# A change to a kernel

A Trainium2 kernel in Tile. Each change is traced through the code before it is run; then its result is given, and at the end why.

## The reference

~~~python
import numpy as np
import jax
import jax.numpy as jnp
def _softmax(x, axis=-1):
    return jax.nn.softmax(x, axis=axis)
def _gelu(x):
    return jax.nn.gelu(x, approximate=True)
def _silu(x):
    return jax.nn.silu(x)
def _sigmoid(x):
    return jax.nn.sigmoid(x)
def _layernorm(x, axis=-1, eps=1e-5):
    m = jnp.mean(x, axis=axis, keepdims=True)
    v = jnp.var(x, axis=axis, keepdims=True)
    return (x - m) / jnp.sqrt(v + eps)
def _scatter_add(tgt, idx, src, axis=0):
    return tgt.at[idx].add(src)
def _segment_sum(src, seg, n):
    return jax.ops.segment_sum(src, seg, n)
kernel_name = 'mk_conv_preact_d2_conv_nchw48_bc757a'
def setup_inputs(seed: int = 0):
    np.random.seed(seed)
    _w = jnp.asarray
    def _rec_inputs():
        import jax
        import jax.numpy as jnp
        _gk = jax.random.key(seed)
        x = -0.0004039 + 1 * jax.random.normal(jax.random.fold_in(_gk, 1), (32, 48, 64, 128), jnp.float32)
        return x
    x = _rec_inputs()
    def _L0_conv_setup():
        import jax, jax.numpy as jnp
        import numpy as np
        B, C, H, W = (32, 48, 64, 128)
        K = 5
        def _conv1d(x, w, b):
            y = jax.lax.conv_general_dilated(x, w, window_strides=(1,), padding=[(2, 2)], dimension_numbers=('NCH', 'OIH', 'NCH'))
            return y + b[None, :, None]
        key = jax.random.key(seed)
        ks = jax.random.split(key, 7)
        s = 0.02
        return {'x': jax.random.normal(ks[0], (B, C, H, W), dtype=jnp.float32), 'down_w': jax.random.normal(ks[1], (C, C, K), dtype=jnp.float32) * s, 'down_b': jax.random.normal(ks[2], (C,), dtype=jnp.float32) * s, 'right_w': jax.random.normal(ks[3], (C, C, K), dtype=jnp.float32) * s, 'right_b': jax.random.normal(ks[4], (C,), dtype=jnp.float32) * s, 'left_w': jax.random.normal(ks[5], (C, C, K), dtype=jnp.float32) * s, 'left_b': jax.random.normal(ks[6], (C,), dtype=jnp.float32) * s}
    _L0_conv_all = _L0_conv_setup()
    _L0_conv_in = {k: v for k, v in _L0_conv_all.items() if k in ('down_w', 'down_b', 'right_w', 'right_b', 'left_w', 'left_b', )}
    del _L0_conv_all
    def _L1_conv_setup():
        import jax, jax.numpy as jnp
        import numpy as np
        B, C, H, W = (32, 48, 64, 128)
        K = 5
        def _conv1d(x, w, b):
            y = jax.lax.conv_general_dilated(x, w, window_strides=(1,), padding=[(2, 2)], dimension_numbers=('NCH', 'OIH', 'NCH'))
            return y + b[None, :, None]
        key = jax.random.key(seed)
        ks = jax.random.split(key, 7)
        s = 0.02
        return {'x': jax.random.normal(ks[0], (B, C, H, W), dtype=jnp.float32), 'down_w': jax.random.normal(ks[1], (C, C, K), dtype=jnp.float32) * s, 'down_b': jax.random.normal(ks[2], (C,), dtype=jnp.float32) * s, 'right_w': jax.random.normal(ks[3], (C, C, K), dtype=jnp.float32) * s, 'right_b': jax.random.normal(ks[4], (C,), dtype=jnp.float32) * s, 'left_w': jax.random.normal(ks[5], (C, C, K), dtype=jnp.float32) * s, 'left_b': jax.random.normal(ks[6], (C,), dtype=jnp.float32) * s}
    _L1_conv_all = _L1_conv_setup()
    _L1_conv_in = {k: v for k, v in _L1_conv_all.items() if k in ('down_w', 'down_b', 'right_w', 'right_b', 'left_w', 'left_b', )}
    del _L1_conv_all
    return {
        "x": x,
        "L0_conv_down_w": _L0_conv_in["down_w"],
        "L0_conv_down_b": _L0_conv_in["down_b"],
        "L0_conv_right_w": _L0_conv_in["right_w"],
        "L0_conv_right_b": _L0_conv_in["right_b"],
        "L0_conv_left_w": _L0_conv_in["left_w"],
        "L0_conv_left_b": _L0_conv_in["left_b"],
        "L1_conv_down_w": _L1_conv_in["down_w"],
        "L1_conv_down_b": _L1_conv_in["down_b"],
        "L1_conv_right_w": _L1_conv_in["right_w"],
        "L1_conv_right_b": _L1_conv_in["right_b"],
        "L1_conv_left_w": _L1_conv_in["left_w"],
        "L1_conv_left_b": _L1_conv_in["left_b"],
    }
def reference(x, L0_conv_down_w, L0_conv_down_b, L0_conv_right_w, L0_conv_right_b, L0_conv_left_w, L0_conv_left_b, L1_conv_down_w, L1_conv_down_b, L1_conv_right_w, L1_conv_right_b, L1_conv_left_w, L1_conv_left_b):
    import jax
    import jax.numpy as jnp
    def _L0_conv_ref(x, down_w, down_b, right_w, right_b, left_w, left_b):
        import jax, jax.numpy as jnp
        import numpy as np
        B, C, H, W = (32, 48, 64, 128)
        K = 5
        def _conv1d(x, w, b):
            y = jax.lax.conv_general_dilated(x, w, window_strides=(1,), padding=[(2, 2)], dimension_numbers=('NCH', 'OIH', 'NCH'))
            return y + b[None, :, None]
        Bb, Cc, Hh, Ww = x.shape
        def step(w, b):
            def f(carry, inp):
                nxt = inp + _conv1d(carry, w, b)
                return (nxt, nxt)
            return f
        xs = jnp.moveaxis(x, 2, 0)
        d0 = xs[0]
        _, d_rest = jax.lax.scan(step(down_w, down_b), d0, xs[1:])
        D = jnp.concatenate([d0[None], d_rest], 0)
        seq = jnp.concatenate([D[Hh - 3::-1], D[Hh - 1:Hh]], 0)
        u0 = D[Hh - 1]
        _, u_rest = jax.lax.scan(step(down_w, down_b), u0, seq)
        U = jnp.concatenate([u0[None], u_rest], 0)[::-1]
        ws = jnp.moveaxis(jnp.moveaxis(U, 0, 2), 3, 0)
        r0 = ws[0]
        _, r_rest = jax.lax.scan(step(right_w, right_b), r0, ws[1:])
        R = jnp.concatenate([r0[None], r_rest], 0)
        l0 = R[Ww - 1]
        _, l_rest = jax.lax.scan(step(left_w, left_b), l0, R[Ww - 2::-1])
        L = jnp.concatenate([l0[None], l_rest], 0)[::-1]
        return jnp.moveaxis(L, 0, 3)
    def _L1_conv_ref(x, down_w, down_b, right_w, right_b, left_w, left_b):
        import jax, jax.numpy as jnp
        import numpy as np
        B, C, H, W = (32, 48, 64, 128)
        K = 5
        def _conv1d(x, w, b):
            y = jax.lax.conv_general_dilated(x, w, window_strides=(1,), padding=[(2, 2)], dimension_numbers=('NCH', 'OIH', 'NCH'))
            return y + b[None, :, None]
        Bb, Cc, Hh, Ww = x.shape
        def step(w, b):
            def f(carry, inp):
                nxt = inp + _conv1d(carry, w, b)
                return (nxt, nxt)
            return f
        xs = jnp.moveaxis(x, 2, 0)
        d0 = xs[0]
        _, d_rest = jax.lax.scan(step(down_w, down_b), d0, xs[1:])
        D = jnp.concatenate([d0[None], d_rest], 0)
        seq = jnp.concatenate([D[Hh - 3::-1], D[Hh - 1:Hh]], 0)
        u0 = D[Hh - 1]
        _, u_rest = jax.lax.scan(step(down_w, down_b), u0, seq)
        U = jnp.concatenate([u0[None], u_rest], 0)[::-1]
        ws = jnp.moveaxis(jnp.moveaxis(U, 0, 2), 3, 0)
        r0 = ws[0]
        _, r_rest = jax.lax.scan(step(right_w, right_b), r0, ws[1:])
        R = jnp.concatenate([r0[None], r_rest], 0)
        l0 = R[Ww - 1]
        _, l_rest = jax.lax.scan(step(left_w, left_b), l0, R[Ww - 2::-1])
        L = jnp.concatenate([l0[None], l_rest], 0)[::-1]
        return jnp.moveaxis(L, 0, 3)
    def _gn(v, G=16, eps=1e-5):
        B_, C_, H_, W_ = v.shape
        g = v.reshape(B_, G, C_ // G, H_, W_)
        m = jnp.mean(g, axis=(2, 3, 4), keepdims=True)
        s = jnp.var(g, axis=(2, 3, 4), keepdims=True)
        return ((g - m) / jnp.sqrt(s + eps)).reshape(v.shape)
    def _ln_c(v, eps=1e-6):
        m = jnp.mean(v, axis=1, keepdims=True)
        s = jnp.var(v, axis=1, keepdims=True)
        return (v - m) / jnp.sqrt(s + eps)
    def _ln_t(v, eps=1e-5):
        m = jnp.mean(v, axis=-1, keepdims=True)
        s = jnp.var(v, axis=-1, keepdims=True)
        return (v - m) / jnp.sqrt(s + eps)
    def _to_tokens(v):
        B_, C_, H_, W_ = v.shape
        return v.reshape(B_, C_, H_ * W_).transpose(0, 2, 1)
    def _from_tokens(t, like):
        B_, C_, H_, W_ = like.shape
        return t.transpose(0, 2, 1).reshape(B_, C_, H_, W_)
    x = x + _L0_conv_ref(_gn(x), L0_conv_down_w, L0_conv_down_b, L0_conv_right_w, L0_conv_right_b, L0_conv_left_w, L0_conv_left_b)
    x = x + _L1_conv_ref(_gn(x), L1_conv_down_w, L1_conv_down_b, L1_conv_right_w, L1_conv_right_b, L1_conv_left_w, L1_conv_left_b)
    return x
~~~

## The kernel

This version passes the check below.

~~~python
from contextlib import ExitStack
import concourse.bass as bass
import concourse.tile as tile
from concourse import mybir
from concourse._compat import with_exitstack
F32 = mybir.dt.float32
AF = mybir.ActivationFunctionType
ALU = mybir.AluOpType
C = 48
ODD = 64
P = ODD + C
TAPS = 5
GROUPS = 16
GN_EPS = 1e-5
G = 4
LANES = 2
NX = 3
DOWN, RIGHT, LEFT = range(3)
SIDES = (slice(0, C), slice(ODD, ODD + C))
@with_exitstack
def kernel_body(
    ctx: ExitStack,
    tc: tile.TileContext,
    x: bass.AP,
    w: bass.AP,
    bias: bass.AP,
    mask: bass.AP,
    out: bass.AP,
):
    nc = tc.nc
    B, _, H, W = x.shape
    HP, WP = H // 2, W // 2
    NCHAINS = B // G
    SEG = 512
    NSEG = HP * W // SEG
    cpool = ctx.enter_context(tc.tile_pool(name="cpool", bufs=1))
    carry_pool = ctx.enter_context(tc.tile_pool(name="carry", bufs=3))
    stat_pool = ctx.enter_context(tc.tile_pool(name="stat", bufs=3))
    dram = ctx.enter_context(tc.tile_pool(name="dram", bufs=1, space=bass.MemoryType.DRAM))
    ps_scan = ctx.enter_context(
        tc.tile_pool(name="ps_scan", bufs=3, space=bass.MemoryType.PSUM)
    )
    ps_stat = ctx.enter_context(
        tc.tile_pool(name="ps_stat", bufs=1, space=bass.MemoryType.PSUM)
    )
    w_sb = cpool.tile([P, 2, 3, 3, P], F32, tag="w_sb", name="w_sb")
    b_sb = cpool.tile([P, 2, 3], F32, tag="b_sb", name="b_sb")
    mask_sb = cpool.tile([P, P], F32, tag="mask_sb", name="mask_sb")
    xts = [cpool.tile([P, HP, W], F32, tag=f"x{i}", name=f"x{i}") for i in range(NX)]
    maps = [
        cpool.tile([P, G, WP, 2, HP], F32, tag=f"map{i}", name=f"map{i}")
        for i in range(LANES)
    ]
    lasts = [
        cpool.tile([P, G, WP], F32, tag=f"last{i}", name=f"last{i}") for i in range(LANES)
    ]
    mid = dram.tile([B, C, H, W], F32, tag="mid", name="mid")
    for i, t in enumerate(xts + maps):
        eng = nc.vector if i % 2 else nc.gpsimd
        eng.memset(t[32:64], 0.0)
    nc.scalar.dma_start(mask_sb, mask)
    nc.scalar.dma_start(b_sb, bias)
    nc.scalar.dma_start(w_sb, w)
    free_x = {"next": 0}
    def rows(ap: bass.AP, b: int, side: int) -> bass.AP:
        return ap[b].rearrange("c (q r) w -> r c q w", r=2)[side]
    def load_x(src: bass.AP, b: int) -> bass.AP:
        xt = xts[free_x["next"]]
        free_x["next"] = (free_x["next"] + 1) % NX
        for side in range(2):
            nc.sync.dma_start(xt[SIDES[side]], rows(src, b, side))
        return xt
    def store_x(dst: bass.AP, b: int, xt: bass.AP):
        for side in range(2):
            nc.sync.dma_start(rows(dst, b, side), xt[SIDES[side]])
    def add_scan(lane: int, j: int, xt: bass.AP):
        nc.gpsimd.tensor_tensor(
            xt, xt, maps[lane][:, j].rearrange("c p r q -> c q (p r)"), ALU.add
        )
    def stats(xt: bass.AP, key: str):
        def small(n, name):
            return stat_pool.tile([P, n], F32, tag=name, name=f"{name}_{key}")
        st = stat_pool.tile([P, NSEG, 6], F32, tag="st", name=f"st_{key}")
        flat = xt.rearrange("c q w -> c (q w)")
        for s in range(NSEG):
            nc.vector.bn_stats(st[:, s, :], flat[:, bass.ts(s, SEG)])
        mv = small(2, "mv")
        nc.vector.bn_aggr(mv, st.rearrange("c s k -> c (s k)"))
        ps = ps_stat.tile([P, 2], F32, tag="ps_stat", name=f"ps_stat_{key}")
        nc.tensor.matmul(ps[:, 0:1], mask_sb, mv[:, 0:1], start=True, stop=True)
        mean = small(1, "mean")
        nc.vector.tensor_copy(mean, ps[:, 0:1])
        dev = small(1, "dev")
        nc.vector.tensor_sub(dev, mv[:, 0:1], mean)
        sq = small(1, "sq")
        nc.vector.scalar_tensor_tensor(sq, dev, dev, mv[:, 1:2], ALU.mult, ALU.add)
        nc.tensor.matmul(ps[:, 1:2], mask_sb, sq, start=True, stop=True)
        var = small(1, "var")
        nc.vector.tensor_scalar(var, ps[:, 1:2], GN_EPS, None, ALU.add)
        std = small(1, "std")
        nc.scalar.activation(std, var, AF.Sqrt)
        r0 = small(1, "r0")
        nc.vector.reciprocal(r0, std)
        t0 = small(1, "t0")
        nc.vector.scalar_tensor_tensor(t0, var, r0, r0, ALU.mult, ALU.mult)
        t1 = small(1, "t1")
        nc.vector.tensor_scalar(t1, t0, -0.5, 1.5, ALU.mult, ALU.add)
        scale = small(1, "scale")
        nc.vector.tensor_mul(scale, r0, t1)
        offset = small(1, "offset")
        nc.vector.scalar_tensor_tensor(offset, mean, -1.0, scale, ALU.mult, ALU.mult)
        return scale, offset
    def normalize(lane: int, j: int, xt: bass.AP, scale: bass.AP, offset: bass.AP):
        view = xt.rearrange("c q (p r) -> c p r q", r=2)
        for hs in range(2):
            hsl = SIDES[hs]
            nc.scalar.activation(
                maps[lane][SIDES[0], j, :, hs, :],
                view[hsl, :, 0, :],
                AF.Identity,
                bias=offset[hsl],
                scale=scale[hsl],
            )
            nc.gpsimd.tensor_scalar(
                maps[lane][SIDES[1], j, :, hs, :],
                view[hsl, :, 1, :],
                scale[hsl],
                offset[hsl],
                ALU.mult,
                ALU.add,
            )
    def step(lane: int, layer: int, way: int, key: str, prev, inp, dst):
        n = prev.shape[2]
        ps = ps_scan.tile([P, G, n], F32, tag=f"ps{lane}", name=f"ps_{key}")
        wt = w_sb[:, layer, way]
        nc.tensor.matmul(ps, wt[:, 1], prev, start=True, stop=False)
        nc.tensor.matmul(
            ps[:, :, 1:n], wt[:, 0], prev[:, :, 0 : n - 1], start=False, stop=False
        )
        nc.tensor.matmul(
            ps[:, :, 0 : n - 1], wt[:, 2], prev[:, :, 1:n], start=False, stop=True
        )
        nc.vector.scalar_tensor_tensor(
            dst, ps, b_sb[:, layer, way : way + 1], inp, ALU.add, ALU.add
        )
    def place(lane: int, h: int, carry: bass.AP):
        q, hs = divmod(h, 2)
        for ws in range(2):
            nc.scalar.copy(maps[lane][SIDES[hs], :, :, ws, q], carry[SIDES[ws]])
    def scan(lane: int, layer: int, key: str, early):
        m, last = maps[lane], lasts[lane]
        def row(h):
            return m[:, :, :, h % 2, h // 2]
        def col(v):
            return m[:, :, v // 2, v % 2, :]
        for h in range(1, H):
            dst = row(h) if h < H - 1 else last
            step(lane, layer, DOWN, f"{key}d{h}", row(h - 1), row(h), dst)
            yield
        place(lane, H - 1, last)
        prev = last
        for h in range(H - 2, -1, -1):
            carry = carry_pool.tile(
                [P, G, WP], F32, tag=f"carry{lane}", name=f"carry_{key}u{h}"
            )
            inp = row(h - 1) if h else last
            step(lane, layer, DOWN, f"{key}u{h}", prev, inp, carry)
            place(lane, h, carry)
            prev = carry
            yield
        for v in range(1, W):
            step(lane, layer, RIGHT, f"{key}r{v}", col(v - 1), col(v), col(v))
            yield
        for v in range(W - 2, -1, -1):
            if v == 24:
                early()
            step(lane, layer, LEFT, f"{key}l{v}", col(v + 1), col(v), col(v))
            yield
    def run_lane(lane: int):
        m = maps[lane]
        chains = list(range(lane, NCHAINS, LANES))
        for ci, chain in enumerate(chains):
            b0 = chain * G
            if ci == 0:
                for j in range(G):
                    xt = load_x(x, b0 + j)
                    normalize(lane, j, xt, *stats(xt, f"{chain}a{j}"))
                    yield
            for layer in range(2):
                src = x if layer == 0 else mid
                loaded = []
                def early():
                    loaded.extend(load_x(src, b0 + j) for j in range(NX - 1))
                yield from scan(lane, layer, f"{chain}L{layer}", early)
                for j in range(G):
                    xt = loaded[j]
                    add_scan(lane, j, xt)
                    if layer == 0:
                        store_x(mid, b0 + j, xt)
                        yield
                        if len(loaded) < G:
                            loaded.append(load_x(src, b0 + len(loaded)))
                        yield
                        normalize(lane, j, xt, *stats(xt, f"{chain}b{j}"))
                        yield
                    else:
                        store_x(out, b0 + j, xt)
                        yield
                        if ci + 1 < len(chains):
                            nxt = load_x(x, chains[ci + 1] * G + j)
                            yield
                        if len(loaded) < G:
                            loaded.append(load_x(src, b0 + len(loaded)))
                        yield
                        if ci + 1 < len(chains):
                            normalize(
                                lane, j, nxt, *stats(nxt, f"{chains[ci + 1]}a{j}")
                            )
                            yield
    lanes = [run_lane(i) for i in range(LANES)]
    stagger = (2 * H + 2 * W) // LANES
    live = [True] * LANES
    tick = 0
    while any(live):
        for i in range(LANES):
            if live[i] and tick >= i * stagger:
                live[i] = next(lanes[i], "end") != "end"
        tick += 1
_WAYS = ("down", "right", "left")
def _weights(np, inputs):
    w = np.zeros((P, 2, 3, 3, P), np.float32)
    b = np.zeros((P, 2, 3), np.float32)
    for layer in range(2):
        for way, name in enumerate(_WAYS):
            taps = np.asarray(inputs[f"L{layer}_conv_{name}_w"]).transpose(2, 1, 0)
            bias = np.asarray(inputs[f"L{layer}_conv_{name}_b"])
            for so in range(2):
                b[SIDES[so], layer, way] = bias
                for si in range(2):
                    for d in range(3):
                        k = 2 * (d - 1) + si - so + TAPS // 2
                        if 0 <= k < TAPS:
                            w[SIDES[si], layer, way, d, SIDES[so]] = taps[k]
    return w, b
def _group_mask(np):
    group = np.full(P, -1)
    for s in SIDES:
        group[s] = np.arange(C) // (C // GROUPS)
    same = (group[:, None] == group[None, :]) & (group[:, None] >= 0)
    return np.where(same, np.float32(GROUPS / (2 * C)), np.float32(0))
def kernel(**inputs):
    import numpy as np
    import concourse.bacc as bacc
    from concourse.bass_utils import run_bass_kernel_spmd
    x = np.ascontiguousarray(inputs["x"])
    w, b = _weights(np, inputs)
    arrays = {"in_x": x, "in_w": w, "in_b": b, "in_mask": _group_mask(np)}
    nc = bacc.Bacc("TRN2", target_bir_lowering=False, num_devices=1)
    args = [
        nc.dram_tensor(name, a.shape, mybir.dt.from_np(a.dtype), kind="ExternalInput").ap()
        for name, a in arrays.items()
    ]
    args.append(nc.dram_tensor("out_0", x.shape, F32, kind="ExternalOutput").ap())
    with tile.TileContext(nc) as tc:
        kernel_body(tc, *args)
    r = run_bass_kernel_spmd(nc, [arrays], core_ids=[0])
    return r.results[0]["out_0"]
~~~

## The check

Each version is built for the chip and then run in the instruction-level simulator with its race detector on. The run must end, and the outputs must be finite and agree with the reference within bounds. A version can fail by a data race, a semaphore race, a deadlock, NaN or inf, wrong values, a read of memory that it has not written, or a refusal by the build. The simulator fills memory that was never written with NaN and refuses most reads of bytes that still belong to an earlier tile. Tile gives a tile its slot at its first write; tiles of one tag take their slots in the order in which the code first writes them, while other ready work may be reordered; a deadlock over slots is found when the kernel is built.

## Change 1, to the kernel above

~~~diff
--- before.py
+++ after.py
@@ -218,14 +218,8 @@
                             )
                             yield
     lanes = [run_lane(i) for i in range(LANES)]
-    stagger = (2 * H + 2 * W) // LANES
-    live = [True] * LANES
-    tick = 0
-    while any(live):
-        for i in range(LANES):
-            if live[i] and tick >= i * stagger:
-                live[i] = next(lanes[i], "end") != "end"
-        tick += 1
+    while lanes:
+        lanes = [lane for lane in lanes if next(lane, "end") != "end"]
 _WAYS = ("down", "right", "left")
 def _weights(np, inputs):
     w = np.zeros((P, 2, 3, 3, P), np.float32)
~~~

### Trace

1. There is one hunk, at the end of `kernel_body`. It drops `stagger`, `live` and `tick`, and drives both generators from the first round with `lanes = [lane for lane in lanes if next(lane, "end") != "end"]`. No shape, tag, index or instruction is altered. What moves is the order in which the two lanes' instructions are written. State shared by the lanes: the three `xts` tiles with `free_x`, the tags of `stat_pool`, the one `ps_stat` slot, and `mid`. Per lane: `maps`, `lasts`, `carry{lane}`, `ps{lane}`.

2. Does the new loop end and run every lane? B=32 and G=4 give NCHAINS=8, so each lane has chains 0,2,4,6 or 1,3,5,7. A generator that returns yields "end" and is dropped. Both lanes have identical yield counts. The list empties, so the driver itself is sound.

3. The old offset was (2·64+2·128)//2 = 192 rounds. A scan yields 63+63+127+127 = 380 times. Lane 1 was thus about half a scan behind lane 0, which separated the phases that use `xts`. Now both lanes are in the same phase in every round, lane 0 first.

4. First rounds: each lane does `xt = load_x(x, b0 + j)` and `normalize(lane, j, xt, *stats(...))` before its yield. Lane 0 j=0 takes x0, lane 1 j=0 takes x1, lane 0 j=1 takes x2, lane 1 j=1 takes x0. Is x0 still needed then? Lane 0's normalize of x0 was written earlier in the same stretch, so the reload comes after its last reader and Tile orders it behind those reads. Eight loads leave `free_x["next"]` = 8 mod 3 = 2.

5. Scan rounds: `step` and `place` touch only per-lane tiles. PSUM has two tags of three bufs plus one `ps_stat` slot. A tile [112,4,n] of fp32 is at most 4·32·4 = 512 bytes (both n = WP = 64 and n = HP = 32 must be looked at: 64 gives 1024 bytes), so one bank each, seven of eight banks. Nothing grows here.

6. Both lanes reach `if v == 24: early()` in the same round. `early` does `loaded.extend(load_x(src, b0 + j) for j in range(NX - 1))`, two loads per lane. Do four loads fit three tiles before any is consumed? Lane 0 takes x2 (image 0) and x0 (image 1). Lane 1, later in that round, takes x1 (image 4) and x2 (image 5). The next index is 0. The first reader of lane 0's x2 is `add_scan(lane, j, xt)`, which comes only after the rest of the scan, some 25 rounds on. So x2 is overwritten before it is read.

7. Could Tile hold the second load until lane 0 has read x2? The `xts` are single tiles made once in `cpool`; a load is simply another write to the same tile. Dependencies follow written order, so the later load waits for the earlier load and lane 0's `add_scan` waits for the later load. There is order, hence no race, but the content is image 5.

8. Consequence: lane 0 j=0 executes `xt = loaded[0]`, x2 becomes image 5 plus the scan of image 0, and `store_x(mid, b0 + j, xt)` writes it to `mid[0]`. The same tile then feeds `stats` and `normalize`. Furthermore, one round later `loaded.append(load_x(src, b0 + len(loaded)))` puts image 2 into x0, while image 1 in x0 has not been added yet, so j=1 is wrong too. The error carries through layer 1 to `out`.

9. Other failures that might precede it: `stats` has no yield inside, so its tags and `ps_stat` are written, used and released in one stretch; no slot cycle arises. Loads of `mid` in layer 1 follow the same lane's stores of those images, all written before. Every tile read has been written, with partitions 48–63 zeroed by `t[32:64]`. The wrong images are ordinary normal data, added and normalised with an epsilon, so values stay finite.

10. Weighing: the build should go through, all accesses are ordered, and the run should end. The certain fault is the x2 overwrite in step 6, present on every schedule because it is fixed by the written order. An image of independent random values in place of the right one is far outside any bounds. Forecast: finite wrong values.

Verdict before the run: it gives wrong values (chance of passing: 3 in 100).

### Result

The version gave wrong values.

~~~text
output 0 (32, 48, 64, 128): relative error 1.027e+00 (under 2e-2 is asked for); farthest at (24, 34, 63, 55): -12.490327835083008 for 10.967466354370117
~~~

## Trying a fix

Step 6 found it, with step 8's drain: output 0's relative error 1.027e+00 against 2e-2 is a foreign image in a tile. A repair must leave each lane one live tile at each reload, in `early` and both drain branches; three tiles then suffice without more SBUF.

~~~diff
--- before.py
+++ after.py
@@ -191,5 +191,5 @@
                 loaded = []
                 def early():
-                    loaded.extend(load_x(src, b0 + j) for j in range(NX - 1))
+                    loaded.extend(load_x(src, b0 + j) for j in range(NX - LANES))
                 yield from scan(lane, layer, f"{chain}L{layer}", early)
                 for j in range(G):
@@ -201,5 +201,4 @@
                         if len(loaded) < G:
                             loaded.append(load_x(src, b0 + len(loaded)))
-                        yield
                         normalize(lane, j, xt, *stats(xt, f"{chain}b{j}"))
                         yield
@@ -212,5 +211,4 @@
                         if len(loaded) < G:
                             loaded.append(load_x(src, b0 + len(loaded)))
-                        yield
                         if ci + 1 < len(chains):
                             normalize(
~~~

`early` now fills two tiles for both lanes. In each drain round lane 0 reloads the spare tile and normalizes its old one before lane 1 reloads that one. In layer 1 `nxt` takes only stored or spare tiles; the last chain, which loses a yield, also reloads only stored ones. No allocation grows. The remaining risk is a waiting reload on the sync queue, but every wait for data or for a tile's earlier readers points backwards in written order, so a pass is likely. Chance of passing: 92 in 100.

The patched version passed the check.

The run confirms the lockstep loop with three tiles (not run on a chip). The patch cures the fault; it gives up one early load per lane and the yields before `normalize`. No run tested the hunks singly. "In each drain round lane 0 reloads" is false: `add_scan`/`store_x` rounds outside the last layer 1 reload nothing, nor does the `normalize` round of a chain's fourth image, and the `nxt` rounds normalize nothing. Nor "must" each lane keep "one live tile": at `nxt` it holds none. `load_x` still hands out tiles unchecked.

## Why change 1 failed

The rule comes from the code: `load_x` advances `free_x["next"]` modulo `NX` without asking whether a tile is still needed, so a tile's last reader must be written before the third later load by either lane. Before the change, the 192-round offset kept one lane's waiting and image rounds inside the other's scan, before its own `early()`, or outside the other's run. A chip would be harmed too (not run): the overwrite is in the program's own order.

The trace in hindsight. The forecast was right, and step 6 decided it. Recounted: eight first loads leave index 2, then x2, x0, x1, x2, leaving 0; 63+63+127+127 = 380; v from 24 to 0 is 25 rounds. In step 5 "touch only per-lane tiles" is false, since `step` also reads the shared `w_sb` and `b_sb`, which nothing rewrites in the scan, and so is "at most 4·32·4 = 512 bytes"; the largest is 4·64·4 = 1024, as the step itself goes on to give, and the bank count of seven holds. Step 8's second overwrite, image 2 into x0 before image 1 is added, is absent from the patched version: each lane loads one image early, and lane 0's first reload takes the third tile. The failing run settles that the values stay finite and the run ends. No step rested on left-out lines.

To carry over. When a change alters how generators that share a hand-rotated tile ring interleave, count, across all of them, the loads written after each load and before its last reader: they must be fewer than the ring's tiles; ordered accesses do not keep the data.
